# A change to a kernel

A Trainium2 kernel in raw Bass. Each change is traced through the code before it is run; then its result is given, and at the end why.

## The inputs

From the reference program:

~~~python
kernel_name = 'mk_xattn_seq_d2_seqx_r8_557a71'
~~~

The reference program's inputs, by name, type and shape:

~~~text
x: float32 [2, 512, 160]
ctx_2048: float32 [2, 154, 256]
fside_S_0: float32 [512]
L0_xattn_W_q: float32 [160, 160]
L0_xattn_W_k: float32 [256, 160]
L0_xattn_W_v: float32 [256, 160]
L0_xattn_W_k_ip: float32 [256, 160]
L0_xattn_W_v_ip: float32 [256, 160]
L0_xattn_W_out: float32 [160, 160]
L0_xattn_b_out: float32 [160]
L1_xattn_a1_wq: float32 [160, 1280]
L1_xattn_a1_wk: float32 [160, 1280]
L1_xattn_a1_wv: float32 [160, 1280]
L1_xattn_a1_wo: float32 [1280, 160]
L1_xattn_a1_bo: float32 [160]
L1_xattn_a2_wq: float32 [160, 1280]
L1_xattn_a2_wk: float32 [256, 1280]
L1_xattn_a2_wv: float32 [256, 1280]
L1_xattn_a2_wo: float32 [1280, 160]
L1_xattn_a2_bo: float32 [160]
L1_xattn_ff_w1: float32 [160, 1280]
L1_xattn_ff_b1: float32 [1280]
L1_xattn_ff_w2: float32 [640, 160]
L1_xattn_ff_b2: float32 [160]
L1_xattn_ln1_g: float32 [160]
L1_xattn_ln1_b: float32 [160]
L1_xattn_ln2_g: float32 [160]
L1_xattn_ln2_b: float32 [160]
L1_xattn_ln3_g: float32 [160]
L1_xattn_ln3_b: float32 [160]
~~~

## The kernel

This version passes the check below. Parts that the changes do not touch are left out, as marked.

~~~python
import concourse.bass as bass
from concourse import mybir
from contextlib import ExitStack
B, S, C = 2, 512, 160
T, E = 154, 256
NIP = 4
TT = T - NIP
HEADS = 20
P = 128
QT = S // P
NT = B * QT
N = B * S
CT = C - P
KC = S // P
EC = E // P
D0 = C // HEADS
D1 = 64
PAIRS = HEADS // 2
G4 = HEADS // 4
FF = 4 * C
FCH = FF // P
TXTAIL = TT - P
TTAIL = T - P
PW = 160
RHS = TT + D0 + NIP
RHT = TXTAIL + D0 + NIP
# ... lines 27 to 31 left out
SEM_SCALE = 0.5
def cross_attention_block_kernel(nc, A, out):
# ... lines 34 to 36 left out
    AX = mybir.AxisListType
    x, ctx_in = A["x"], A["ctx_2048"]
    with ExitStack() as stack:
        def sb(name, shape, dt=F32):
            return stack.enter_context(nc.sbuf_tensor(name, shape, dt))
        def sem(name):
            return stack.enter_context(nc.semaphore(name))
# ... lines 44 to 48 left out
        ident = sb("ident", [P, P])
        X = sb("X", [P, NT, C])
        nTm, nTt = sb("nTm", [P, N]), sb("nTt", [3 * CT, N])
# ... lines 52 to 56 left out
        smask = sb("smask", [P, QT])
        cm, ct = sb("cm", [P, B, E]), sb("ct", [TTAIL, B, E])
        cT = sb("cT", [P, EC, B, T])
        cT4 = sb("cT4", [P, EC, B, 4, 32])
# ... lines 61 to 68 left out
        def sb0(name, shape, dt=F32):
            return first.enter_context(nc.sbuf_tensor(name, shape, dt))
        wq0, wq0t = sb0("wq0", [P, C]), sb0("wq0t", [CT, C])
        wkv0 = sb0("wkv0", [P, 4, EC, C])
        wo0, wo0t = sb0("wo0", [P, C]), sb0("wo0t", [CT, C])
        wqe, wqet = sb0("wqe", [P, HEADS, 32]), sb0("wqet", [CT, HEADS, 32])
        wke = sb0("wke", [P, 2, EC, HEADS, 32])
        ipn, ips, ipj = sb0("ipn", [B * NIP, E]), sb0("ips", [B * NIP, 4]), sb0("ipj", [B * NIP, E])
# ... lines 77 to 88 stand in the diff
        P0 = sb0("P0", [P, 5, 4, PW])
# ... lines 90 to 96 stand in the diff
        f1 = sb0("f1", [P, NT, HEADS, NIP])
        f2 = sb0("f2", [P, NT, HEADS, NIP])
        FT = sb0("FT", [4 * HEADS, N])
        TX = sb0("TX", [P, NT, HEADS, D0])
        first.close()
        XN = sb("XN", [P, NT, C + 2 * CT])
        nTh, nTl, nT3 = sb("nTh", [P, N], F32R), sb("nTl", [P, N], F32R), sb("nT3", [3 * CT, N], F32R)
# ... lines 104 to 117 left out
        def sba(name, shape, dt=F32R):
# ... lines 119 to 133 left out
        loaded_x, loaded_ctx = sem("loaded_x"), sem("loaded_ctx")
        loaded_w0, loaded_small = sem("loaded_w0"), sem("loaded_small")
        masks_ready = sem("masks_ready")
        spread_ready = sem("spread_ready")
        ip_ready = sem("ip_ready")
        stored = sem("stored")
        ps_ready = sem("ps_ready")
        by_act, by_dve = sem("by_act"), sem("by_dve")
        hi_ready = sem("hi_ready")
        dve_step = sem("dve_step")
        pool_step = sem("pool_step")
        pool_held = sem("pool_held")
        s_ipn = sem("s_ipn")
# ... lines 147 to 158 stand in the diff
        count = {name: sum(e == eng for _, e in USES[:k + 1]) for k, (name, eng) in enumerate(USES)}
        def bank_of(name):
            k = index[name]
            return bank[k % 8] if k < index["n1_m0"] else bank[(k - index["n1_m0"]) % 4]
        def make(pe, name):
            k = index[name]
            if 8 <= k < index["n1_m0"]:
                taken(pe, USES[k - 8][0])
            return bank_of(name)
        def taken(eng, name):
            eng.wait_ge(by_act if USES[index[name]][1] == "act" else by_dve, count[name])
        def made(eng, name):
            eng.wait_ge(ps_ready, index[name] + 1)
            return bank_of(name)
        q0_ready, s0_ready, m0_ready = sem("q0_ready"), sem("s0_ready"), sem("m0_ready")
# ... lines 174 to 179 stand in the diff
                 "kh", "qh", "vh", "misc6", "misc7", "taken6", "taken7")
        at = [{n: sem(f"{n}_{kind}") for n in names} for kind in ("self", "cross")]
        zeroed = sem("zeroed")
        ff_raw, ff_w, ff_g, ff_a, ff_gel, ff_hid = (sem(f"ff_{n}") for n in ("raw", "w", "g", "a", "gel", "hid"))
        ff_out, x_final = sem("ff_out"), sem("x_final")
        def reach(eng, sem_, n):
            if isinstance(n, int) and n <= 0:
# ... lines 187 to 216 left out
        def finish(a, kind, ins):
            ins.then_inc(at[a][f"misc{ {n: bk for n, _, bk in MISC[a]}[kind] }"], 1)
# ... lines 219 to 222 left out
        def take(a, kind, ins):
            ins.then_inc(at[a][f"taken{ {n: bk for n, _, bk in MISC[a]}[kind] }"], 1)
# ... lines 225 to 230 left out
        def _(sp):
            for b in range(B):
                sp.dma_start(cm[:, b, :], ctx_in[b, 0:P, :]).then_inc(loaded_ctx, 16)
                sp.dma_start(ct[:, b, :], ctx_in[b, P:T, :]).then_inc(loaded_ctx, 16)
                sp.dma_start(ipn[b * NIP:(b + 1) * NIP, :], ctx_in[b, TT:T, :]).then_inc(loaded_ctx, 16)
            sp.dma_start(X[:, :, :], x.rearrange("b (t p) c -> p (b t) c", p=P)).then_inc(loaded_x, 16)
            for name, k in W_IN:
                sp.dma_start(wkv0[:, k, :, :], A[name].rearrange("(c p) n -> p c n", p=P)).then_inc(loaded_w0, 16)
            sp.dma_start(wq0[:, :], A["L0_xattn_W_q"][0:P, :]).then_inc(loaded_w0, 16)
            sp.dma_start(wq0t[:, :], A["L0_xattn_W_q"][P:C, :]).then_inc(loaded_w0, 16)
            sp.dma_start(wo0[:, :], A["L0_xattn_W_out"][0:P, :]).then_inc(loaded_w0, 16)
            sp.dma_start(wo0t[:, :], A["L0_xattn_W_out"][P:C, :]).then_inc(loaded_w0, 16)
# ... lines 243 to 256 left out
            def load_pair(i, a):
# ... lines 258 to 262 left out
                for n in ("q", "k", "v"):
                    src = A[f"L1_xattn_{pre}_w{n}"]
                    sp.dma_start(raw[n][:, :], src[0:P, bass.ds(i * P, P)]).then_inc(q["raw"], 16)
                    if src.shape[0] == E:
                        sp.dma_start(rawt[n][:, :], src[P:E, bass.ds(i * P, P)]).then_inc(q["raw"], 16)
# ... lines 268 to 281 left out
            for k in range(3):
                sp.dma_start(f1rawt[k * CT:(k + 1) * CT, :], ff1[P:C, :]).then_inc(ff_raw, 16)
# ... lines 284 to 286 left out
            rows = out.rearrange("b (t p) c -> p (b t) c", p=P)
            for k, t in enumerate(range(0, NT, 3)):
                n = min(3, NT - t)
                sp.wait_ge(x_final, k + 1)
                sp.dma_start(rows[:, t:t + n, :], X[:, t:t + n, :]).then_inc(stored, 16)
            sp.wait_ge(stored, 16 * 3)
        @block.gpsimd
        def _(pool):
            steps = 0
            def hold(sem_, value):
                if isinstance(value, int) and value <= 0:
                    return
                pool.wait_ge(sem_, value)
                pool.sem_inc(pool_held, 1)
            def link(ins):
                nonlocal steps
# ... lines 303 to 333 stand in the diff
                                 .broadcast_to([P, B, HEADS, NIP])).then_inc(ip_ready, 1)
            for c in range(EC):
                for b in range(B):
                    pool.tensor_copy(cT4[:, c, b, :, 0:TTAIL],
                                     cT[:, c, b, P:T].rearrange("p (j n) -> p j n", j=1)
                                     .broadcast_to([P, 4, TTAIL])).then_inc(ip_ready, 1)
            def split_weights(names, q, before):
                for n in names:
                    pool.tensor_copy(wh[n][:, :], raw[n][:, :]).then_inc(q["w"], 1)
                    pool.tensor_copy(w3[n][:, :], rawt[n][0:3 * CT, :]).then_inc(q["w"], 1)
# ... lines 344 to 351 left out
            def weights1(i):
                if inside(i, 0, 1, PAIRS):
                    hold(q["raw"], i * 192 + 192)
                    if not isinstance(i, int) or i > 0:
                        bk, n = shared(0, i - 1, 0, "v")
                        hold(q[f"misc{bk}"], n)
                    split_weights(("q", "k", "v"), q, i * 12)
            weights1(0)
            def queries0(i, n):
                if inside(i, 0, 1, QT):
# ... lines 362 to 367 stand in the diff
                    hold(p0_ready, i * STEPS0 + k + 1)
                    hold(t0_ready, i * STEPS0 + k - 1)
                    pool.tensor_copy(P0t[:, k % 2, :, :], P0[:, k % STEPS0 % 5, :, P:PW]).then_inc(p0t_ready, 1)
            def save0(i, b):
                if inside(i, 0, 1, QT):
                    hold(u0_taken, i * 2 * STEPS0 + 2 * (b + 1) * G4)
# ... lines 374 to 378 left out
            def first_block(i):
                for k in range(STEPS0):
                    tails0(i, k + 2)
                    if k == 0:
                        save0(i - 1, 1)
# ... lines 384 to 390 stand in the diff
            tails0(0, 1)
            sweep(pool, QT, first_block)
            save0(QT - 1, 1)
            pool.wait_ge(loaded_small, 16 * SMALL)
            taken(pool, "x_t1")
            pool.tensor_tensor(X[:, :, :], X[:, :, :], brow[:, 0:1, :].broadcast_to([P, NT, C]), ALU.add)\
# ... lines 397 to 402 left out
            def after_norm(k):
                pool.wait_ge(xn_ready, B * (k + 1))
                pool.tensor_tensor(X[:, :, :], X[:, :, :], brow[:, k + 1:k + 2, :].broadcast_to([P, NT, C]),
                                   ALU.add).then_inc(bias_added, 1)
            def spread(a, i, b):
# ... lines 408 to 414 left out
                pool.tensor_copy(rsp[:, :, :, :], rden[:, b, :, :].rearrange("p t (h o) -> p t h o", o=1)
                                 .broadcast_to([P, QT, 2, D1])).then_inc(q["rsp"], 1)
# ... lines 417 to 423 left out
            def weights2(i):
                if inside(i, 0, 1, PAIRS):
# ... lines 426 to 430 left out
                    for c, src in enumerate((raw, rawt)):
                        pool.tensor_copy(cwk[:, c, :], src["k"][:, :]).then_inc(r["w"], 1)
                    split_weights(("q",), r, i * 6 + 2)
            def value_weights2(i):
                if inside(i, 0, 1, PAIRS):
# ... lines 436 to 439 left out
                    for c, src in enumerate((raw, rawt)):
                        pool.tensor_copy(cwv[:, c, :], src["v"][:, :]).then_inc(r["wv"], 1)
            def tails2(i, k):
                if inside(i, k, 4, 4 * PAIRS):
                    hold(r["p"], i * 8 + 2 * k + 2)
                    hold(r["t"], i * 4 + k - 1)
                    pool.tensor_copy(P2t[:, k % 2, :, :], P2[:, k % 2, :, P:PW]).then_inc(r["pt"], 1)
# ... lines 447 to 485 left out
        def _(act):
            def copy(out_, in_, **kw):
                return act.activation(out_, in_, ACT.Copy, **kw)
            act.wait_ge(square_ready, 1)
            act.activation(ips[:, 3:4], ips[:, 1:2], ACT.Sqrt).then_inc(root_ready, 1)
# ... lines 491 to 504 stand in the diff
                copy(GV[:, b, :, P:TT], ps[:, P:TT].rearrange("p (h t) -> p h t", h=1)
                     .broadcast_to([P, HEADS, TXTAIL]), scale=2.0)
# ... lines 507 to 512 stand in the diff
                v, g = k // G4, k % G4
                reach(act, m0_ready, i * STEPS0 + k + 1)
                reach(act, u0_taken, i * 2 * STEPS0 + 2 * k - 8)
                if g == 0:
                    reach(act, st0_saved, i * 6 + 3 * v - 3)
                for j in range(4):
                    ins = act.activation(P0[:, k % 5, j, 0:TT],
# ... lines 520 to 523 left out
            def evac0(i, k):
# ... lines 525 to 529 left out
                copy(PT0t[:, k % 2, :], bank45[:, 1, 0:P]).then_inc(pt0_ready, 1)
            def first_block(i):
                for k in range(STEPS0):
                    exps0(i, k + 2)
                    evac0(i, k + 1)
            exps0(0, 0)
            exps0(0, 1)
            evac0(0, 0)
# ... lines 538 to 551 stand in the diff
                for b in range(B):
                    act.wait_ge(xn_ready, B * (n - 1) + b + 1)
                    t = slice(b * QT, (b + 1) * QT)
                    copy(XN[:, t, C:C + 2 * CT].rearrange("p t (r c) -> p t r c", r=2),
                         XN[:, t, P:C].rearrange("p t (r c) -> p t r c", r=1).broadcast_to([P, QT, 2, CT]))\
# ... lines 557 to 560 left out
                for b in range(B):
                    cols = slice(b * S, (b + 1) * S)
                    for part, full, high, rows, c in (("m", nTm, nTh, P, o), ("t", nTt, nT3, 3 * CT, o + 2)):
                        ps = made(act, f"n{n}_{part}{b}")
                        for dst in (full, high):
                            ins = act.activation(dst[0:rows, cols], ps[0:rows, :], ACT.Identity,
                                                 scale=gcol[0:rows, c:c + 1], bias=gcol[0:rows, c + 1:c + 2])
                        ins.then_inc(by_act, 1)
            def out_weights(a, i, v):
# ... lines 570 to 573 left out
                copy(wo[:, :], raw["o"][:, :]).then_inc(q["wo"], 1)
# ... lines 575 to 581 left out
            def high1(i, v, kind):
# ... lines 583 to 591 left out
                elif kind == "q":
                    copy(qS[0:64, b, 0, :], ps[0:64, :], scale=D1 ** -0.5)
                    copy(qS[64:P, b, 1, :], ps[64:P, :], scale=D1 ** -0.5).then_inc(q["qh"], 1)
                else:
# ... lines 596 to 599 left out
                    copy(vH[:, b, 1, :, 64:P], ps[:, :, 64:P]).then_inc(q["vh"], 1)
# ... lines 601 to 611 left out
            def high_p(i, k):
                reach(act, q["t"], i * 16 + k + 1)
                reach(act, q["pv"], i * 16 + k - 3)
                copy(pH[:, k % 4, :], bank[2 + k % 2]).then_inc(q["ph"], 1)
# ... lines 616 to 651 left out
            def high2(i, v, kind):
# ... lines 653 to 656 left out
                if kind == "k":
                    copy(k2H[0:64, b, 0, :], ps[0:64, 0:T])
                    copy(k2H[64:P, b, 1, :], ps[64:P, 0:T]).then_inc(r["kh"], 1)
                else:
                    copy(q2H[:, b, :], ps, scale=D1 ** -0.5).then_inc(r["qh"], 1)
# ... lines 662 to 678 left out
            for c in range(FCH):
                for h in range(B):
                    reach(act, ff_g, c * B + h + 1)
                    reach(act, ff_hid, (c - 2) * B + h + 1)
                    act.activation(gel[:, c % 2, h * S:(h + 1) * S], bank[2 + h], ACT.Gelu,
                                   bias=b1col[:, FCH + c:FCH + c + 1]).then_inc(ff_gel, 1)
        @block.vector
        def _(dve):
            steps = 0
            def link(ins):
                nonlocal steps
# ... lines 690 to 695 stand in the diff
            dve.tensor_scalar(ips[:, 1:2], ips[:, 0:1], TINY, None, ALU.max).then_inc(square_ready, 1)
            dve.wait_ge(root_ready, 1)
            link(dve.tensor_scalar(ips[:, 1:2], ips[:, 3:4], EPS_NORM, None, ALU.max))
            link(dve.reciprocal(ips[:, 2:3], ips[:, 1:2]))
            dve.tensor_scalar(ipj[:, :], ipn[:, :], ips[:, 2:3], None, ALU.mult).then_inc(s_ipn, 1)
            dve.wait_ge(masks_ready, 1)
# ... lines 702 to 713 stand in the diff
                g = int(name.split("_")[1])
                if name[0] == "K":
                    link(dve.tensor_scalar(tm0[:, n % 2, 0:B * T], hi0[:, n % 2, 0:B * T].bitcast(F32),
                                           sign_k[:, 0:1], None, ALU.mult))
                    for j in range(4):
                        r = slice(32 * j, 32 * j + 32)
                        ins = dve.scalar_tensor_tensor(
                            out=KB0[r, g, :, j, :], in0=ps[r, 0:B * T].rearrange("p (b t) -> p b t", b=B),
                            scalar=low_k[r, 0:1], in1=tm0[r, n % 2, 0:B * T].rearrange("p (b t) -> p b t", b=B),
# ... lines 723 to 749 stand in the diff
                v, g = k // G4, k % G4
                sc = (bank01, bank23)[k % 2][:, :, 0:2 * T].rearrange("p k (j t) -> p k j t", j=2)
                reach(dve, s0_ready, i * STEPS0 + k + 1)
                if g == 0:
                    reach(dve, st0_saved, i * 6 + 3 * v - 3)
                dve.tensor_reduce(nmax0[:, k % 5, :].rearrange("p (k j) -> p k j", k=2), sc[:, :, :, 0:TT], AX.X,
                                  ALU.max, negate=True)
                dve.tensor_copy(st0[:, v % B, 4 * g:4 * g + 4, 2 + D0 + NIP:ST].rearrange("p (k j) n -> p k j n", k=2),
                                sc[:, :, :, TT:T]).then_inc(m0_ready, 1)
            def norms0(i, k):
                b, g = k // G4, k % G4
                for j in range(4):
# ... lines 762 to 764 left out
                    dve.tensor_tensor_reduce(out=P0[:, k % 5, j, 0:TT], in0=u[:, 0:TT], in1=P0[:, k % 5, j, 0:TT],
                                             scale=1.0, scalar=0.0, op0=ALU.mult, op1=ALU.add,
# ... lines 767 to 775 left out
                    norms0(i, k)
            max0(0, 0)
            max0(0, 1)
            max0(0, 2)
            sweep(dve, QT, first_block)
# ... lines 781 to 811 stand in the diff
                                  made(dve, f"out_{k}")[:, 0:2 * C].rearrange("p (t c) -> p t c", t=2), ALU.add)\
                    .then_inc(by_dve, 1)
            dve.wait_ge(by_dve, sum(e == "dve" for _, e in USES))
            norms = 0
            def norm():
                nonlocal steps, norms
                for t in range(NT):
                    dve.bn_stats(bn6[:, t, :], X[:, t, :]).then_inc(dve_step, 1)
                for t in range(NT):
                    dve.wait_ge(dve_step, steps + t + 1)
                    dve.bn_aggr(mv[:, t, :], bn6[:, t, :]).then_inc(dve_step, 1)
                steps += 2 * NT
                dve.wait_ge(dve_step, steps)
                dve.tensor_scalar(var[:, :], mv[:, :, 1], EPS_LN, None, ALU.add).then_inc(square_ready, 1)
# ... lines 826 to 834 left out
                for b in range(B):
                    cols = slice(b * S, (b + 1) * S)
# ... lines 837 to 850 left out
            def inverse_sums(a, i, v):
# ... lines 852 to 855 left out
                dve.reciprocal(rden[:, v, :, :], den[:, v, :, :]).then_inc(q["rden"], 1)
# ... lines 857 to 893 left out
            def scale_out1(i, v):
# ... lines 895 to 899 left out
                dve.tensor_tensor(oT[:, b, :], bank[4 + b], rbs[:, :], ALU.mult).then_inc(q["o"], 1)
# ... lines 901 to 927 left out
            def max2(i, k):
                if not inside(i, k, 4, 4 * PAIRS):
                    return
                for j in range(2):
                    reach(dve, r["s"], i * 8 + 2 * k + j + 1)
                    dve.tensor_reduce(nmax2[:, k % 2, 2 * j:2 * j + 2],
                                      bank[j][:, 0:2 * T].rearrange("p (h t) -> p h t", h=2),
                                      AX.X, ALU.max, negate=True).then_inc(r["m"], 1)
# ... lines 936 to 942 left out
            def values2(i, v):
# ... lines 944 to 950 left out
                for j in range(2):
                    for h in range(2):
                        rows = slice(64 * j + 32 * h, 64 * j + 32 * h + 32)
# ... lines 954 to 971 left out
            def scale_out2(i, v):
                gone(dve, 1, i, v, "sums")
                reach(dve, r["pv"], i * 4 + 2 * v + 2)
                dve.tensor_tensor(oT[:, v, :], bank[5], rbs[:, :], ALU.mult).then_inc(r["o"], 1)
# ... lines 976 to 1004 left out
            for c in range(FCH):
                for h in range(B):
# ... lines 1007 to 1009 left out
                    cols = slice(h * S, (h + 1) * S)
                    dve.scalar_tensor_tensor(out=hid[:, c % 2, cols], in0=bank[h], scalar=b1col[:, c:c + 1],
                                             in1=gel[:, c % 2, cols], op0=ALU.add, op1=ALU.mult).then_inc(ff_hid, 1)
# ... lines 1013 to 1019 left out
        def _(pe):
            def done(ins):
                ins.then_inc(ps_ready, 1)
            pe.wait_ge(masks_ready, 1)
# ... lines 1024 to 1036 left out
            def turn(src, kind):
                for part, cols in (("m", slice(0, P)), ("t", slice(P, C))):
                    for h in range(B):
                        ps = make(pe, f"{kind}_{part}{h}")
                        for t in range(QT):
                            ins = pe.transpose(ps[0:cols.stop - cols.start, t * P:(t + 1) * P],
                                               src[:, h * QT + t, cols], ident[:, :])
# ... lines 1044 to 1065 stand in the diff
                for b in range(B):
                    ps = make(pe, f"GVt_{b}" if tail else f"GV_{b}")
                    at_ = 0
                    lo = P if tail else 0
                    for width, rhs in ((TT - lo, lambda c: cT[:, c, b, lo:TT]), (C, lambda c: wkv0[:, 2, c, :]),
                                       (NIP, lambda c: ipT[:, c, b * NIP:(b + 1) * NIP])):
                        for c in range(EC):
                            lhs = cT4[:, c, b, :, :] if tail else cT[:, c, b, 0:P]
                            ins = pe.matmul(ps[:, at_:at_ + width], lhs, rhs(c), start=(c == 0), stop=(c == EC - 1))
                        at_ += width
                    done(ins)
            for b in range(B):
                ps = make(pe, f"VB_{b}")
                for c in range(EC):
# ... lines 1080 to 1088 stand in the diff
                v, g = k // G4, k % G4
                reach(pe, q0_ready, i * STEPS0 + k + 1)
                reach(pe, p0_ready, i * STEPS0 + k - 1)
                sc = (bank01, bank23)[k % 2]
                for j in range(2):
                    ins = pe.matmul(sc[:, j, 0:2 * T], qs0[:, v % B, g, :], KB0[:, g, v % B, 2 * j:2 * j + 2, :],
                                    start=True, stop=True)
                ins.then_inc(s0_ready, 1)
            def turn0(i, k):
# ... lines 1098 to 1104 left out
                pe.transpose(bank45[:, 1, 0:P], P0t[:, k % 2, :, :], ident[:, :]).then_inc(t0_ready, 1)
            def mix0(i, n):
                b, g = n // G4, n % G4
                reach(pe, pt0_ready, i * STEPS0 + n + 1)
                for k in range(2):
# ... lines 1110 to 1113 left out
                    ins = pe.matmul(bank67[:, k, 0:2 * RHS].rearrange("p (j t) -> p j t", j=2)[:, :, P:RHS],
                                    PT0t[:, n % 2, :], GVt[:, b, g, 2 * k:2 * k + 2, :], start=False, stop=True,
                                    skip_group_check=True)
# ... lines 1117 to 1119 left out
                    scores0(i, k + 3)
                    turn0(i, k + 1)
                    mix0(i, k)
            scores0(0, 0)
            scores0(0, 1)
# ... lines 1125 to 1156 stand in the diff
                    for part, cols in (("m", slice(0, P)), ("t", slice(P, C + 2 * CT))):
                        ps = make(pe, f"n{n}_{part}{b}")
                        pe.wait_ge(xn_ready if part == "m" else xn3_ready, B * (n - 1) + b + 1)
                        for t in range(QT):
                            ins = pe.transpose(ps[0:cols.stop - cols.start, t * P:(t + 1) * P],
                                               XN[:, b * QT + t, cols], ident[:, :])
                        done(ins)
# ... lines 1164 to 1193 left out
            def inputs1(i, v, kind):
# ... lines 1195 to 1202 left out
                else:
                    for k in range(KC):
                        o, cols = ps[:, k * P:(k + 1) * P], slice(b * S + k * P, b * S + (k + 1) * P)
# ... lines 1206 to 1208 left out
                        ins = pe.matmul(o, nT3[:, cols], w3["v"][:, :], start=False, stop=True,
                                        skip_group_check=True)
# ... lines 1211 to 1298 left out
            def scores2(i, k):
# ... lines 1300 to 1305 left out
                for j in range(2):
                    reach(pe, r["p"], i * 8 + 2 * k + j - 1)
                    o, t = bank[j][:, 0:2 * T], 2 * half + j
                    cols = slice(t * P, (t + 1) * P)
                    pe.matmul(o, q2H[:, b, cols], k2H[:, b, :, :], start=True, stop=False)
                    pe.matmul(o, q2H[:, b, cols], k2L[:, b, :, :], start=False, stop=False)
                    pe.matmul(o, q2L[:, b, cols], k2H[:, b, :, :], start=False, stop=True).then_inc(r["s"], 1)
            def turn2(i, k):
# ... lines 1314 to 1324 left out
                pe.transpose(bank[4][:, 0:P], P2t[:, k % 2, :, :], ident[:, :]).then_inc(r["t"], 1)
            def mix2(i, k):
# ... lines 1327 to 1334 left out
                for j in range(2):
                    o = half * 256 + j * P
                    ins = pe.matmul(bank[5][:, o:o + P], vZ2t[:, b, j, :], P2Tt[:, k % 2, :], start=False, stop=True,
                                    skip_group_check=True)
# ... lines 1339 to 1375 left out
            def ff_back(c):
                for t in range(NT):
                    if t % QT == 0:
                        reach(pe, ff_hid, c * B + t // QT + 1)
                    ins = pe.matmul(bank[4 + t // 3][:, t % 3 * C:(t % 3 + 1) * C], hid[:, c % 2, t * P:(t + 1) * P],
                                    f2w[:, c, :], start=(c == 0 and t % 3 == 0), stop=(c == FCH - 1),
                                    skip_group_check=True)
# ... lines 1383 to 1407 left out
~~~

## The check

Each version is built for the chip and then run in the instruction-level simulator with its race detector on. The run must end, and the outputs must be finite and agree with the reference within bounds. A version can fail by a data race, a semaphore race, a deadlock, NaN or inf, wrong values, a read of memory that it has not written, or a refusal by the build. The simulator fills memory that was never written with NaN and refuses most reads of bytes that still belong to an earlier tile.

## Change 1, to the kernel above

~~~diff
--- before.py
+++ after.py
@@ -77,12 +77,15 @@
         ipR = sb0("ipR", [P, EC, B, HEADS, NIP])
         ipT = sb0("ipT", [P, EC, B * NIP])
         low_q, low_k = sb0("low_q", [P, 1]), sb0("low_k", [P, 1])
+        lows_q = sb0("lows_q", [P, 1])
         sign_q, sign_k = sb0("sign_q", [P, 1]), sb0("sign_k", [P, 1])
         QT0 = sb0("QT0", [P, G4, N], F32R)
         KB0 = sb0("KB0", [P, G4, B, 4, T], F32R)
         hi0, tm0 = sb0("hi0", [P, 2, 512], F32R), sb0("tm0", [P, 2, 512])
         GV, GVt = sb0("GV", [P, B, HEADS, RHS]), sb0("GVt", [P, B, G4, 4, RHT])
         VB0 = sb0("VB0", [4 * HEADS, B, C])
+        VT0, VT0t = sb0("VT0", [P, B, 4 * HEADS]), sb0("VT0t", [CT, B, 4 * HEADS])
+        VW0 = sb0("VW0", [4 * HEADS, B, C])
         bmask = sb0("bmask", [4 * HEADS, C])
         qs0 = sb0("qs0", [P, B, G4, P], F32R)
         nmax0 = sb0("nmax0", [P, 5, 4])
@@ -90,7 +93,6 @@
         P0t = sb0("P0t", [P, 2, 4, 32])
         PT0, PT0t = sb0("PT0", [P, 2, 4, P]), sb0("PT0t", [P, 2, P])
         den0 = sb0("den0", [P, B, HEADS])
-        scl = sb0("scl", [P, 512])
         st0 = sb0("st0", [P, B, HEADS, ST])
         sta = sb0("sta", [P, NT, HEADS, ST])
         h1, h2, h3 = sb0("h1", [P, NT, HEADS]), sb0("h2", [P, NT, HEADS]), sb0("h3", [P, NT, HEADS])
@@ -147,12 +149,14 @@
         square_ready, root_ready = sem("square_ready"), sem("root_ready")
         USES = [("cT0", "act"), ("cT1", "act"), ("ipT", "dve"),
                 ("x_m0", "act"), ("x_m1", "act"), ("x_t0", "dve"), ("x_t1", "dve")]
-        USES += [(f"K0_{g}", "dve") for g in range(G4)]
-        USES += [(f"Q0_{g}_{h}", "dve") for g in range(G4) for h in range(B)]
         USES += [("GV_0", "act"), ("GV_1", "act"), ("GVt_0", "dve"), ("GVt_1", "dve"),
                  ("VB_0", "dve"), ("VB_1", "dve")]
-        USES += [("F_0", "act"), ("F_1", "act"), ("O_m0", "act"), ("O_m1", "act"), ("O_t0", "act"),
-                 ("O_t1", "act")] + [(f"out_{k}", "dve") for k in range(4)]
+        USES += [(f"K0_{g}", "dve") for g in range(G4)]
+        USES += [("VT_0", "act"), ("VT_1", "act"), ("VW_0", "act"), ("VW_1", "act")]
+        USES += [(f"Q0_{b}_{g}", "dve") for b in range(B) for g in range(G4)]
+        for b in range(B):
+            USES += [(f"TX_m{b}", "act"), (f"TX_t{b}", "act")]
+        USES += [("F_0", "act"), ("F_1", "act")] + [(f"out_{k}", "dve") for k in range(4)]
         for k in (1, 2, 3):
             USES += [(f"n{k}_{p}", "act") for p in ("m0", "t0", "m1", "t1")]
         index = {name: k for k, (name, _) in enumerate(USES)}
@@ -174,6 +178,7 @@
         p0_ready, p0t_ready, t0_ready, pt0_ready = sem("p0_ready"), sem("p0t_ready"), sem("t0_ready"), sem("pt0_ready")
         u0_ready, u0_taken, st0_saved = sem("u0_ready"), sem("u0_taken"), sem("st0_saved")
         f_ready, fe_ready, fn_ready = sem("f_ready"), sem("fe_ready"), sem("fn_ready")
+        tx_ready = sem("tx_ready")
         xn_ready, xn3_ready, bias_added = sem("xn_ready"), sem("xn3_ready"), sem("bias_added")
         nl_ready = sem("nl_ready")
         names = ("raw", "rawo", "w", "wv", "wo", "s", "m", "p", "pt", "t", "ph", "pd", "pv", "rden", "rsp", "o",
@@ -303,31 +308,22 @@
                 steps += 1
                 ins.then_inc(pool_step, 1)
                 pool.wait_ge(pool_step, steps)
-            pool.memset(ident[:, :], 0.0).then_inc(pool_step, 1)
+            link(pool.memset(ident[:, :], 0.0))
+            pool.affine_select(out=ident[:, :], in_=ident[:, :], compare_op=ALU.not_equal, fill=1.0,
+                               base=0, pattern=[[-1, P]], channel_multiplier=1).then_inc(masks_ready, 1)
+            pool.memset(wke[:, :, :, :, :], 0.0)
+            pool.memset(wqe[:, :, :], 0.0)
+            pool.memset(wqet[:, :, :], 0.0).then_inc(masks_ready, 1)
+            pool.memset(cT4[:, :, :, :, :], 0.0).then_inc(pool_step, 1)
             pool.memset(bmask[:, :], 1.0).then_inc(pool_step, 1)
-            pool.memset(KB0[:, :, :, :, :].bitcast(F32), 0.0).then_inc(pool_step, 1)
-            pool.memset(GVt[:, :, :, :, :], 0.0).then_inc(pool_step, 1)
-            pool.memset(P0[:, :, :, TT:PW], 0.0).then_inc(pool_step, 1)
-            pool.memset(cT4[:, :, :, :, :], 0.0).then_inc(pool_step, 1)
-            pool.memset(wqe[:, :, :], 0.0).then_inc(pool_step, 1)
-            pool.memset(wqet[:, :, :], 0.0).then_inc(pool_step, 1)
-            pool.memset(wke[:, :, :, :, :], 0.0).then_inc(pool_step, 1)
-            steps += 9
+            steps += 2
             pool.wait_ge(pool_step, steps)
-            link(pool.affine_select(out=ident[:, :], in_=ident[:, :], compare_op=ALU.not_equal, fill=1.0,
-                                    base=0, pattern=[[-1, P]], channel_multiplier=1))
             bm = bmask[:, :].rearrange("p (h d) -> p h d", d=D0)
             link(pool.affine_select(out=bm, in_=bm, compare_op=ALU.is_ge, fill=0.0, base=0,
                                     pattern=[[-NIP, HEADS], [0, D0]], channel_multiplier=1))
             pool.affine_select(out=bm, in_=bm, compare_op=ALU.is_ge, fill=0.0, base=NIP - 1,
                                pattern=[[NIP, HEADS], [0, D0]], channel_multiplier=-1).then_inc(masks_ready, 1)
-            pool.wait_ge(loaded_w0, 16 * 8)
-            for dst, src in [(wqe[:, :, 0:24], wq0[:, :]), (wqet[:, :, 0:24], wq0t[:, :])] + [
-                    (wke[:, k, c, :, 0:24], wkv0[:, k, c, :]) for k in range(2) for c in range(EC)]:
-                rows = src.shape[0]
-                pool.tensor_copy(dst.rearrange("p h (r d) -> p h r d", r=3),
-                                 src.rearrange("p (h r d) -> p h r d", r=1, d=D0)
-                                 .broadcast_to([rows, HEADS, 3, D0])).then_inc(spread_ready, 1)
+            pool.memset(P0[:, :, :, TT:PW], 0.0).then_inc(masks_ready, 1)
             taken(pool, "cT1")
             for c in range(EC):
                 pool.tensor_copy(ipR[:, c, :, :, :], cT[:, c, :, TT:T].rearrange("p b (h n) -> p b h n", h=1)
@@ -362,6 +358,8 @@
                     if not isinstance(i, int) or i > 0:
                         hold(s0_ready, (i - 1) * STEPS0 + n + 1)
                     b, g = n // G4, n % G4
+                    if isinstance(i, int) and i == 0:
+                        taken(pool, f"Q0_{b}_{g}")
                     pool.tensor_copy(qs0[:, b, g, :], QT0[:, g, bass.ds(i * P + b * S, P)]).then_inc(q0_ready, 1)
             def tails0(i, k):
                 if inside(i, k, STEPS0, QT * STEPS0):
@@ -384,7 +382,6 @@
                     if k == 5:
                         save0(i, 0)
                     queries0(i + 1, k)
-            taken(pool, f"Q0_{G4 - 1}_{B - 1}")
             for n in range(STEPS0):
                 queries0(0, n)
             tails0(0, 0)
@@ -491,14 +488,16 @@
             for c in range(EC):
                 copy(cT[:, c, :, :], made(act, f"cT{c}")[:, 0:B * T].rearrange("p (b t) -> p b t", b=B))\
                     .then_inc(by_act, 1)
+            act.wait_ge(masks_ready, 2)
+            act.wait_ge(loaded_w0, 16 * 8)
             for h in range(B):
                 copy(nTm[:, h * S:(h + 1) * S], made(act, f"x_m{h}")).then_inc(by_act, 1)
-            for n, (name, _) in enumerate([u for u in USES if u[0][:3] in ("K0_", "Q0_")]):
-                if n >= 2:
-                    taken(act, [u[0] for u in USES if u[0][:3] in ("K0_", "Q0_")][n - 2])
-                cols = B * T if name[0] == "K" else 512
-                copy(hi0[:, n % 2, 0:cols], made(act, name)[:, 0:cols],
-                     scale=1.0 if name[0] == "K" else D0 ** -0.5).then_inc(hi_ready, 1)
+            for dst, src in [(wke[:, k, c, :, 0:24], wkv0[:, k, c, :]) for k in range(2) for c in range(EC)] + [
+                    (wqe[:, :, 0:24], wq0[:, :]), (wqet[:, :, 0:24], wq0t[:, :])]:
+                rows = src.shape[0]
+                copy(dst.rearrange("p h (r d) -> p h r d", r=3),
+                     src.rearrange("p (h r d) -> p h r d", r=1, d=D0)
+                     .broadcast_to([rows, HEADS, 3, D0])).then_inc(spread_ready, 1)
             for b in range(B):
                 ps = made(act, f"GV_{b}")
                 copy(GV[:, b, :, 0:P], ps[:, 0:P].rearrange("p (h t) -> p h t", h=1).broadcast_to([P, HEADS, P]))
@@ -507,6 +506,20 @@
                 copy(GV[:, b, :, TT:TT + D0], ps[:, TT:TT + C].rearrange("p (h d) -> p h d", d=D0))
                 copy(GV[:, b, :, TT + D0:RHS], ps[:, TT + C:TT + C + NIP].rearrange("p (h n) -> p h n", h=1)
                      .broadcast_to([P, HEADS, NIP])).then_inc(by_act, 1)
+            halves = [u[0] for u in USES if u[0][:3] in ("K0_", "Q0_")]
+            for n, name in enumerate(halves):
+                if n == G4:
+                    for b in range(B):
+                        ps = made(act, f"VT_{b}")
+                        copy(VT0[:, b, :], ps[:, 0:4 * HEADS])
+                        copy(VT0t[:, b, :], ps[0:CT, 4 * HEADS:8 * HEADS]).then_inc(by_act, 1)
+                    for b in range(B):
+                        copy(VW0[:, b, :], made(act, f"VW_{b}")[0:4 * HEADS, 0:C]).then_inc(by_act, 1)
+                if n >= 2:
+                    taken(act, halves[n - 2])
+                cols = B * T if name[0] == "K" else 512
+                copy(hi0[:, n % 2, 0:cols], made(act, name)[:, 0:cols],
+                     scale=1.0 if name[0] == "K" else D0 ** -0.5).then_inc(hi_ready, 1)
             def exps0(i, k):
                 if not inside(i, k, STEPS0, QT * STEPS0):
                     return
@@ -538,14 +551,14 @@
             sweep(act, QT, first_block)
             act.wait_ge(square_ready, 2)
             act.activation(h1[:, :, :], h3[:, :, :], ACT.Sqrt).then_inc(root_ready, 1)
-            act.wait_ge(f_ready, 1)
-            act.activation(f2[:, :, :, :], f1[:, :, :, :], ACT.Exp).then_inc(fe_ready, 1)
-            for h in range(B):
-                copy(FT[:, h * S:(h + 1) * S], made(act, f"F_{h}")[0:4 * HEADS, :]).then_inc(by_act, 1)
-            for h in range(B):
-                copy(nTm[:, h * S:(h + 1) * S], made(act, f"O_m{h}")).then_inc(by_act, 1)
-            for h in range(B):
-                copy(nTt[0:CT, h * S:(h + 1) * S], made(act, f"O_t{h}")[0:CT, :]).then_inc(by_act, 1)
+            for b in range(B):
+                cols, t = slice(b * S, (b + 1) * S), slice(b * QT, (b + 1) * QT)
+                copy(nTm[:, cols], made(act, f"TX_m{b}")).then_inc(by_act, 1)
+                copy(nTt[0:CT, cols], made(act, f"TX_t{b}")[0:CT, :]).then_inc(by_act, 1)
+                act.wait_ge(f_ready, b + 1)
+                act.activation(f2[:, t, :, :], f1[:, t, :, :], ACT.Exp).then_inc(fe_ready, 1)
+            for b in range(B):
+                copy(FT[:, b * S:(b + 1) * S], made(act, f"F_{b}")[0:4 * HEADS, :]).then_inc(by_act, 1)
             def norm_out(n):
                 act.wait_ge(square_ready, n + 2)
                 act.activation(root[:, :], var[:, :], ACT.Sqrt).then_inc(root_ready, 1)
@@ -690,6 +703,10 @@
                 steps += 1
                 ins.then_inc(dve_step, 1)
                 dve.wait_ge(dve_step, steps)
+            dve.memset(KB0[:, :, :, :, :].bitcast(F32), 0.0).then_inc(dve_step, 1)
+            dve.memset(GVt[:, :, :, :, :], 0.0).then_inc(dve_step, 1)
+            steps += 2
+            dve.wait_ge(dve_step, steps)
             dve.wait_ge(loaded_ctx, 96)
             link(dve.tensor_tensor_reduce(out=ipj[:, :], in0=ipn[:, :], in1=ipn[:, :], scale=1.0, scalar=0.0,
                                           op0=ALU.mult, op1=ALU.add, accum_out=ips[:, 0:1]))
@@ -702,12 +719,30 @@
             heads = ident[:, :].rearrange("p (j r) -> p j r", j=4)
             link(dve.tensor_reduce(low_q[:, :], heads[:, :, 16:24], AX.XY, ALU.add))
             link(dve.tensor_reduce(low_k[:, :], heads[:, :, 8:16], AX.XY, ALU.add))
+            dve.tensor_scalar(lows_q[:, :], low_q[:, :], D0 ** -0.5, None, ALU.mult).then_inc(dve_step, 1)
+            steps += 1
             link(dve.tensor_scalar(sign_q[:, :], low_q[:, :], -2.0, 1.0, ALU.mult, ALU.add))
             link(dve.tensor_scalar(sign_k[:, :], low_k[:, :], -2.0, 1.0, ALU.mult, ALU.add))
             dve.tensor_copy(ipT[:, :, :], made(dve, "ipT")[:, 0:EC * B * NIP].rearrange("p (c n) -> p c n", c=EC))\
                 .then_inc(by_dve, 1)
             for h in range(B):
                 dve.tensor_copy(nTt[0:CT, h * S:(h + 1) * S], made(dve, f"x_t{h}")[0:CT, :]).then_inc(by_dve, 1)
+            for b in range(B):
+                ps = made(dve, f"GVt_{b}")
+                for j in range(4):
+                    r = slice(32 * j, 32 * j + 32)
+                    dve.tensor_copy(GVt[r, b, :, j, 0:TXTAIL], ps[r, 0:TXTAIL].rearrange("p (g t) -> p g t", g=1)
+                                    .broadcast_to([32, G4, TXTAIL]))
+                    dve.tensor_copy(GVt[r, b, :, j, TXTAIL:TXTAIL + D0],
+                                    ps[r, TXTAIL:TXTAIL + C].rearrange("p (g j d) -> p g j d", j=4, d=D0)[:, :, j, :])
+                    ins = dve.tensor_copy(GVt[r, b, :, j, TXTAIL + D0:RHT],
+                                          ps[r, TXTAIL + C:TXTAIL + C + NIP].rearrange("p (g n) -> p g n", g=1)
+                                          .broadcast_to([32, G4, NIP]))
+                ins.then_inc(by_dve, 1)
+            dve.wait_ge(masks_ready, 4)
+            for b in range(B):
+                dve.tensor_tensor(VB0[:, b, :], made(dve, f"VB_{b}")[0:4 * HEADS, 0:C], bmask[:, :], ALU.mult)\
+                    .then_inc(by_dve, 1)
             for n, (name, _) in enumerate([u for u in USES if u[0][:3] in ("K0_", "Q0_")]):
                 ps = made(dve, name)
                 dve.wait_ge(hi_ready, n + 1)
@@ -723,27 +758,11 @@
                             op0=ALU.mult, op1=ALU.add)
                     ins.then_inc(by_dve, 1)
                 else:
-                    h = int(name.split("_")[2])
+                    h, g = (int(v) for v in name.split("_")[1:])
                     link(dve.tensor_scalar(tm0[:, n % 2, :], hi0[:, n % 2, :].bitcast(F32), sign_q[:, 0:1], None,
                                            ALU.mult))
-                    link(dve.tensor_scalar(scl[:, :], ps, D0 ** -0.5, low_q[:, 0:1], ALU.mult, ALU.mult))
-                    dve.tensor_tensor(QT0[:, g, h * S:(h + 1) * S], scl[:, :], tm0[:, n % 2, :], ALU.add)\
-                        .then_inc(by_dve, 1)
-            for b in range(B):
-                ps = made(dve, f"GVt_{b}")
-                for j in range(4):
-                    r = slice(32 * j, 32 * j + 32)
-                    dve.tensor_copy(GVt[r, b, :, j, 0:TXTAIL], ps[r, 0:TXTAIL].rearrange("p (g t) -> p g t", g=1)
-                                    .broadcast_to([32, G4, TXTAIL]))
-                    dve.tensor_copy(GVt[r, b, :, j, TXTAIL:TXTAIL + D0],
-                                    ps[r, TXTAIL:TXTAIL + C].rearrange("p (g j d) -> p g j d", j=4, d=D0)[:, :, j, :])
-                    ins = dve.tensor_copy(GVt[r, b, :, j, TXTAIL + D0:RHT],
-                                          ps[r, TXTAIL + C:TXTAIL + C + NIP].rearrange("p (g n) -> p g n", g=1)
-                                          .broadcast_to([32, G4, NIP]))
-                ins.then_inc(by_dve, 1)
-            for b in range(B):
-                dve.tensor_tensor(VB0[:, b, :], made(dve, f"VB_{b}")[0:4 * HEADS, 0:C], bmask[:, :], ALU.mult)\
-                    .then_inc(by_dve, 1)
+                    dve.scalar_tensor_tensor(out=QT0[:, g, h * S:(h + 1) * S], in0=ps, scalar=lows_q[:, 0:1],
+                                             in1=tm0[:, n % 2, :], op0=ALU.mult, op1=ALU.add).then_inc(by_dve, 1)
             def max0(i, k):
                 if not inside(i, k, STEPS0, QT * STEPS0):
                     return
@@ -781,31 +800,32 @@
             reach(dve, st0_saved, 6 * QT)
             sq, sums = sta[:, :, :, 0], sta[:, :, :, 1]
             text, dots, simg = sta[:, :, :, 2:2 + D0], sta[:, :, :, 2 + D0:2 + D0 + NIP], sta[:, :, :, 2 + D0 + NIP:ST]
-            def wide(t, n):
-                return t[:, :, :].rearrange("p t (h o) -> p t h o", o=1).broadcast_to([P, NT, HEADS, n])
             dve.tensor_scalar(h3[:, :, :], sq, TINY, None, ALU.max).then_inc(square_ready, 1)
+            link(dve.reciprocal(h2[:, :, :], sums))
+            batches = [slice(b * QT, (b + 1) * QT) for b in range(B)]
+            def wide(t, k, n):
+                return t[:, k, :].rearrange("p t (h o) -> p t h o", o=1).broadcast_to([P, QT, HEADS, n])
+            for k in batches:
+                dve.tensor_tensor(TX[:, k, :, :], text[:, k], wide(h2, k, D0), ALU.mult).then_inc(tx_ready, 1)
             dve.wait_ge(root_ready, 2)
+            dve.wait_ge(tx_ready, B)
             link(dve.scalar_tensor_tensor(out=h2[:, :, :], in0=sums, scalar=EPS_NORM, in1=h1[:, :, :],
                                           op0=ALU.mult, op1=ALU.max))
             link(dve.reciprocal(h1[:, :, :], h2[:, :, :]))
-            link(dve.tensor_tensor(f1[:, :, :, :], dots, wide(h1, NIP), ALU.mult))
-            link(dve.scalar_tensor_tensor(out=f2[:, :, :, :], in0=f1[:, :, :, :], scalar=SEM_SCALE, in1=simg,
-                                          op0=ALU.mult, op1=ALU.add))
-            link(dve.tensor_reduce(h2[:, :, :], f2[:, :, :, :], AX.X, ALU.max))
-            dve.tensor_tensor(f1[:, :, :, :], f2[:, :, :, :], wide(h2, NIP), ALU.subtract).then_inc(f_ready, 1)
-            link(dve.reciprocal(h3[:, :, :], sums))
-            dve.tensor_tensor(TX[:, :, :, :], text, wide(h3, D0), ALU.mult).then_inc(dve_step, 1)
-            steps += 1
-            dve.wait_ge(fe_ready, 1)
-            link(dve.tensor_reduce(h1[:, :, :], f2[:, :, :, :], AX.X, ALU.add))
-            link(dve.reciprocal(h2[:, :, :], h1[:, :, :]))
+            for k in batches:
+                link(dve.tensor_tensor(f1[:, k, :, :], dots[:, k], wide(h1, k, NIP), ALU.mult))
+                link(dve.scalar_tensor_tensor(out=f2[:, k, :, :], in0=f1[:, k, :, :], scalar=SEM_SCALE,
+                                              in1=simg[:, k], op0=ALU.mult, op1=ALU.add))
+                link(dve.tensor_reduce(h2[:, k, :], f2[:, k, :, :], AX.X, ALU.max))
+                dve.tensor_tensor(f1[:, k, :, :], f2[:, k, :, :], wide(h2, k, NIP), ALU.subtract).then_inc(f_ready, 1)
             dve.wait_ge(loaded_small, 16 * SMALL)
-            for b in range(B):
-                ins = dve.tensor_tensor(h3[:, b * QT:(b + 1) * QT, :], h2[:, b * QT:(b + 1) * QT, :],
-                                        smask[:, :].rearrange("p (t o) -> p t o", o=1).broadcast_to([P, QT, HEADS]),
-                                        ALU.mult)
-            link(ins)
-            dve.tensor_tensor(f1[:, :, :, :], f2[:, :, :, :], wide(h3, NIP), ALU.mult).then_inc(fn_ready, 1)
+            for b, k in enumerate(batches):
+                dve.wait_ge(fe_ready, b + 1)
+                link(dve.tensor_reduce(h1[:, k, :], f2[:, k, :, :], AX.X, ALU.add))
+                link(dve.reciprocal(h2[:, k, :], h1[:, k, :]))
+                link(dve.tensor_tensor(h3[:, k, :], h2[:, k, :], smask[:, :].rearrange("p (t o) -> p t o", o=1)
+                                       .broadcast_to([P, QT, HEADS]), ALU.mult))
+                dve.tensor_tensor(f1[:, k, :, :], f2[:, k, :, :], wide(h3, k, NIP), ALU.mult).then_inc(fn_ready, 1)
             dve.wait_ge(bias_added, 1)
             for k in range(4):
                 dve.tensor_tensor(X[:, 2 * k:2 * k + 2, :], X[:, 2 * k:2 * k + 2, :],
@@ -1044,22 +1064,6 @@
                         done(ins)
             pe.wait_ge(loaded_x, 16)
             turn(X, "x")
-            pe.wait_ge(spread_ready, 6)
-            taken(pe, "cT1")
-            for g in range(G4):
-                ps = make(pe, f"K0_{g}")[:, 0:B * T].rearrange("p (b t) -> p b t", b=B)
-                for k, cols in ((0, slice(0, TT)), (1, slice(TT, T))):
-                    for c in range(EC):
-                        ins = pe.matmul(ps[:, :, cols], wke[:, k, c, 4 * g:4 * g + 4, :], cT[:, c, :, cols],
-                                        start=(c == 0), stop=(c == EC - 1))
-                done(ins)
-            taken(pe, "x_m1")
-            taken(pe, "x_t1")
-            for g in range(G4):
-                for h in range(B):
-                    ps = make(pe, f"Q0_{g}_{h}")
-                    pe.matmul(ps, wqe[:, 4 * g:4 * g + 4, :], nTm[:, h * S:(h + 1) * S], start=True, stop=False)
-                    done(pe.matmul(ps, wqet[:, 4 * g:4 * g + 4, :], nTt[0:CT, h * S:(h + 1) * S], start=False, stop=True))
             pe.wait_ge(ip_ready, EC + EC * B)
             taken(pe, "ipT")
             for tail in range(2):
@@ -1080,9 +1084,35 @@
                     ins = pe.matmul(ps[0:4 * HEADS, 0:C], ipR[:, c, b, :, :], wkv0[:, 3, c, :],
                                     start=(c == 0), stop=(c == EC - 1))
                 done(ins)
-            taken(pe, "GVt_1")
-            taken(pe, "VB_1")
-            taken(pe, "GV_1")
+            pe.wait_ge(spread_ready, 6)
+            taken(pe, "cT1")
+            for g in range(G4):
+                ps = make(pe, f"K0_{g}")[:, 0:B * T].rearrange("p (b t) -> p b t", b=B)
+                for k, cols in ((0, slice(0, TT)), (1, slice(TT, T))):
+                    for c in range(EC):
+                        ins = pe.matmul(ps[:, :, cols], wke[:, k, c, 4 * g:4 * g + 4, :], cT[:, c, :, cols],
+                                        start=(c == 0), stop=(c == EC - 1))
+                done(ins)
+            for b in range(B):
+                ps = make(pe, f"VT_{b}")
+                taken(pe, f"VB_{b}")
+                pe.transpose(ps[:, 0:4 * HEADS], VB0[:, b, 0:P], ident[0:4 * HEADS, 0:4 * HEADS])
+                done(pe.transpose(ps[0:CT, 4 * HEADS:8 * HEADS], VB0[:, b, P:C], ident[0:4 * HEADS, 0:4 * HEADS]))
+            for b in range(B):
+                ps = make(pe, f"VW_{b}")
+                taken(pe, f"VT_{b}")
+                pe.matmul(ps[0:4 * HEADS, 0:C], VT0[:, b, :], wo0[:, :], start=True, stop=False)
+                done(pe.matmul(ps[0:4 * HEADS, 0:C], VT0t[:, b, :], wo0t[:, :], start=False, stop=True))
+            taken(pe, "x_m1")
+            taken(pe, "x_t1")
+            for b in range(B):
+                cols = slice(b * S, (b + 1) * S)
+                for g in range(G4):
+                    ps = make(pe, f"Q0_{b}_{g}")
+                    pe.matmul(ps, wqe[:, 4 * g:4 * g + 4, :], nTm[:, cols], start=True, stop=False)
+                    done(pe.matmul(ps, wqet[:, 4 * g:4 * g + 4, :], nTt[0:CT, cols], start=False, stop=True))
+            taken(pe, f"Q0_{B - 1}_{G4 - 1}")
+            taken(pe, "VW_1")
             def scores0(i, k):
                 if not inside(i, k, STEPS0, QT * STEPS0):
                     return
@@ -1125,32 +1155,31 @@
             scores0(0, 2)
             turn0(0, 0)
             sweep(pe, QT, first_block)
-            pe.wait_ge(fn_ready, 1)
-            for h in range(B):
-                ps = make(pe, f"F_{h}")
+            for b in range(B):
+                pe.wait_ge(tx_ready, b + 1)
+                for part, lo, hi in (("m", 0, P), ("t", P, C)):
+                    ps = make(pe, f"TX_{part}{b}")
+                    for t in range(QT):
+                        tx = TX[:, b * QT + t, :, :].rearrange("p h d -> p (h d)")
+                        ins = pe.transpose(ps[0:hi - lo, t * P:(t + 1) * P], tx[:, lo:hi], ident[:, :])
+                    done(ins)
+            for b in range(B):
+                pe.wait_ge(fn_ready, b + 1)
+                ps = make(pe, f"F_{b}")
                 for t in range(QT):
                     ins = pe.transpose(ps[0:4 * HEADS, t * P:(t + 1) * P],
-                                       f1[:, h * QT + t, :, :].rearrange("p h n -> p (h n)"), ident[:, :])
+                                       f1[:, b * QT + t, :, :].rearrange("p h n -> p (h n)"), ident[:, :])
                 done(ins)
-            for part, lo, hi in (("m", 0, P), ("t", P, C)):
-                for b in range(B):
-                    ps = make(pe, f"O_{part}{b}")[0:hi - lo, :]
-                    taken(pe, f"F_{b}")
-                    pe.matmul(ps, VB0[:, b, lo:hi], FT[:, b * S:(b + 1) * S], start=True, stop=False,
-                              skip_group_check=True)
-                    for t in range(QT):
-                        tx = TX[:, b * QT + t, :, :].rearrange("p h d -> p (h d)")
-                        ins = pe.matmul(ps[:, t * P:(t + 1) * P], tx[:, lo:hi], ident[:, :], start=False,
-                                        stop=True, skip_group_check=True)
-                    done(ins)
             for k in range(4):
+                b = k // 2
                 ps = make(pe, f"out_{k}")
-                taken(pe, "O_t1")
+                taken(pe, f"F_{b}")
                 for j in range(2):
-                    t = 2 * k + j
-                    pe.matmul(ps[:, j * C:(j + 1) * C], nTm[:, t * P:(t + 1) * P], wo0[:, :], start=True, stop=False)
-                    ins = pe.matmul(ps[:, j * C:(j + 1) * C], nTt[0:CT, t * P:(t + 1) * P], wo0t[:, :], start=False,
-                                    stop=True)
+                    t = slice((2 * k + j) * P, (2 * k + j + 1) * P)
+                    o = ps[:, j * C:(j + 1) * C]
+                    pe.matmul(o, nTm[:, t], wo0[:, :], start=True, stop=False)
+                    pe.matmul(o, nTt[0:CT, t], wo0t[:, :], start=False, stop=False)
+                    ins = pe.matmul(o, FT[:, t], VW0[:, b, :], start=False, stop=True)
                 done(ins)
             def turn_norm(n):
                 for b in range(B):
~~~

### Trace

1. Inventory, in diff order.
 - Tiles: `lows_q`, `VT0`, `VT0t`, `VW0` added, `scl` removed.
 - `USES` reordered, with VT, VW and TX entries added and the O entries gone.
 - `tx_ready` added.
 - Pool: memsets reordered, `masks_ready` now reaches 4, the spread copies and `pool.wait_ge(loaded_w0, 16 * 8)` removed.
 - Pool `queries0`: takes per `Q0_{b}_{g}`.
 - ACT: waits on `masks_ready` and `loaded_w0`, spread copies into `wke/wqe/wqet`, the halves loop moved behind GV, VT/VW evacuation.
 - ACT tail: TX, exp per batch, FT.
 - DVE: memsets of `KB0/GVt`, `lows_q`, GVt/VB evacuation moved earlier, Q0 fused.
 - DVE tail: per batch.
 - PE: GV/GVt/VB before K0, then VT, VW, Q0.
 - PE tail: TX transposes, F, three-term out.

2. Space. `scl` frees 2048 B per partition. `VT0` 640, `VT0t` 640, `VW0` 1280 and `lows_q` 4 come in, a net of about +516 B before padding. The growth is small and the total cannot be formed.

3. Numbering. cT0 0, cT1 1, ipT 2, x_m0 3, x_m1 4, x_t0 5, x_t1 6, GV_0 7, GV_1 8, GVt 9-10, VB 11-12, K0 13-17, VT 18-19, VW 20-21, Q0 22-31, TX 32-35, F 36-37, out 38-41, n1_m0 42. Does each engine follow this order? PE makes GV, GVt, VB, K0, VT, VW, Q0, TX_m0, TX_t0, TX_m1, TX_t1, F, out: equal. ACT counts cT, x_m, GV, VT, VW, TX, F in that order. DVE counts ipT, x_t, GVt, VB, K0, Q0, out. Counts and indices agree.

4. Could the new order lock up? `VT_0` (18) needs GVt_1 taken plus VB_0 taken, both before K0 on DVE. ACT reaches VT at n == 5, after the five K0 `hi0` copies; K0_4 there needs `taken(halves[2])`, which DVE gives from hi_ready 3. `VW_1` (21) needs K0_0, and `Q0_0_0` (22) needs K0_1. `Q0_1_4` (31) needs Q0_0_1 (23). Every wait points backwards, so no cycle appears.

5. Pool start. `link` gives pool_step 1, the cT4 and bmask memsets give 3, and `steps += 2` makes 3: consistent. `masks_ready` goes 1 (ident), 2 (wqet), 3 (bmask), 4 (P0 tail). The `wke` and `wqe` memsets carry no increment of their own. The Trainium skill's TensorE page calls the GPSIMD queue strict FIFO per Q7 core, and the wqet increment needs all eight cores, so ACT's `wait_ge(masks_ready, 2)` covers them. DVE waits for 4 before using `bmask`.

6. The P0 tail: written by Pool, read by Pool in `tails0`, with the old own-engine wait gone. Is there another edge? DVE waits for masks_ready 4, then produces Q0, and Pool executes `taken(pool, f"Q0_{b}_{g}")` before `tails0`. The edge closes through DVE.

7. `KB0` and `GVt` zeros: DVE waits for dve_step 2 before its later writes. PE reads follow `taken(pe, "Q0_1_4")`, the highest DVE count so far, and `taken(pe, "VW_1")` covers GV_1.

8. Operands. VT transposes take [80,128] and [80,32] into columns 0:80 and 80:160 of one bank, with ident[0:80,0:80]. VW contracts K = 128 and K = 32 into [80,160]. The Q0 fusion has one PSUM input, and `lows_q` is finished before the following link returns. All are legal and the algebra holds: `lows_q*ps + sign*hi` equals the old expression.

9. Removed waits. The old Pool wait on `loaded_w0` stood before `spread_ready`, and PE waited for `spread_ready >= 6` before K0 and therefore before GV. Now PE runs, after `turn(X, "x")`:
 `pe.wait_ge(ip_ready, EC + EC * B)`, `taken(pe, "ipT")`, then matmuls whose rhs is `wkv0[:, 2, c, :]`.
 What orders this with SP's `dma_start(wkv0[:, k, :, :], ...).then_inc(loaded_w0, 16)`?
 - ip_ready: Pool passes `taken(pool, "cT1")` and its own memsets; no `loaded_w0` remains there.
 - ipT: by_dve 1, whose chain is ctx loads, masks and root_ready; no weights.
 - `make("GV_0")`: k = 7, no wait. `make("GV_1")`: k = 8 waits for cT0, by_act 1. GVt_0 waits for cT1, by_act 2. ACT does both cT copies before `act.wait_ge(loaded_w0, 16 * 8)`.
 - `loaded_x`: the X DMA. The Trainium skill's DMA page says completion is not FIFO per issuing engine, and SP issues wkv0 after X anyway.
 The first edge carrying the weights is `make("VB_0")`, k = 11, waiting for x_m0 (by_act 3), which follows ACT's wait. That is after the GV_0 and GV_1 reads, and after the GVt reads, whose k = 10 waits only for ipT.

10. Could an earlier PE wait help? PE lines 1024 to 1036 are left out; they lie in the cT/ipT stretch, and no printed PE line waits on `loaded_w0`. The printed lines give no edge, so the read of `wkv0[:, 2]` and its DMA write are unordered.

11. Remaining places. wo0 for VW and wke for K0 follow `spread_ready` 6, hence ACT's weight wait. Tail: DVE waits for tx_ready 2 before overwriting h2; exp per batch is gated by f_ready b+1, and DVE resumes on fe_ready b+1. TX banks 0-3 were last read by DVE before `tx_ready`; F banks 4-5 follow ACT's evacuations through DVE. out_k waits for F_b, whose ACT count includes all TX copies. In each out bank the j = 0 group ends before j = 1 clears bits.

12. Weighing. The unordered weight read by PE against the SP load of `wkv0` exists in every schedule, because the edge is missing rather than late. If the matmul ran before the bytes landed, it would meet unwritten memory. The forecast is a data race on `wkv0`, with the left-out PE lines as the doubt.

Verdict before the run: it fails with a data race (chance of passing: 21 in 100).

### Result

The version failed with a data race.

~~~text
RaceCondition: Single-core race (core 0)
READ(wkv0) without proper synchronization with prior op WRITE(wkv0) that updates loaded_w0 to 48, but this READ only waited on loaded_w0 >= 0. The prior op is SDMA packets on HWDGE queue of SP (qSPDynamicHW) engines 0,1,2,3,4,5,6,7,8,9,10,11,12,13,14,15 (#9 on engine 0).
Prior Instruction I-61 :  SP DMACopy out=[dt.float32@wkv0_set+640:[[1280, 128], [160, 2], [1, 160]]] in=[dt.float32@in_L0_xattn_W_v_set:[[160, 128], [20480, 2], [1, 160]]] queue=qSPDynamicHW mode=Copy oob_is_err=True cce_op=AluOpType.bypass single_packet=False ant_dge_precooked=True  update:S[loaded_w0]+=16
Current Instruction I-3682 :  PE Matmult out=[dt.float32@bank67_set+662:[[1024, 128], [1, 160]]] in=[dt.float32@wkv0_set+640:[[1280, 128], [1, 160]], dt.float32@cT_set:[[616, 128], [1, 128]]] start_tensor_calc=True stop_tensor_calc=False tile_size=(128, 128) tile_position=(0, 0) 
~~~

## Trying a fix

Step 9 found this fault. I-61 is SP's load of `wkv0[:, 2]`, which takes `loaded_w0` to 48; I-3682 is PE's `C`-wide GV matmul, with `loaded_w0` >= 0 waited. PE needs the full count, 16 * 8, before its first weight read.

~~~diff
--- before.py
+++ after.py
@@ -1065,4 +1065,5 @@
             pe.wait_ge(loaded_x, 16)
             turn(X, "x")
+            pe.wait_ge(loaded_w0, 16 * 8)
             pe.wait_ge(ip_ready, EC + EC * B)
             taken(pe, "ipT")
~~~

The wait stands before all GV, GVt and VB matmuls and counts all eight weight loads, so the reads of `wkv0[:, 2]` and `wkv0[:, 3]` are covered. SP's printed loads wait for nothing from PE, so no cycle is likely, and no count or tile changes. The doubt is a second fault behind this one, in the reordered tail or in left-out SP loads over the memory of the first block. Chance of passing: 81 in 100.

The patched version passed the check.

The run confirms that PE lacked an order after the weight loads, and the check found no second fault behind it; the patched version was not run on a chip. The wait cures the race and keeps the new order. It gives up the overlap of GV and GVt with loads they do not read, such as `wo0`. It could also stand just before `for tail in range(2):`. That no left-out SP load conflicts was a guess, which the pass bears out.

## Why change 1 failed

The deciding rule is in the Trainium skill's DMA page: data has landed only once the full completion count has arrived, and completion is not FIFO per issuing engine. Before the change, Pool's weight wait stood ahead of its spread copies, and PE met `pe.wait_ge(spread_ready, 6)` before GV. A chip could be harmed too, since PE may multiply stale bytes (not run).

The trace in hindsight. The forecast was right. Step 9 decided it: it listed the waits from `loaded_x` on and found the first weight edge at `VB_0`, index 11, through `x_m0`. Step 10 rested its doubt on the left-out PE lines, and the result settles that they hold no such wait. In step 11, "TX banks 0-3 were last read by DVE" is unsupported and probably wrong: the input of the `exps0` activation is not printed, but PE waits for `p0_ready` before it reuses these score banks, which points to ACT's exp as the last reader. The patched version's pass raises no objection to that place in the simulator.

To carry over. When matmuls are moved ahead of a semaphore wait that ordered them only indirectly behind a weight DMA, list every wait still in front of them and check that one of them leads back to that DMA's full completion count.
